# A change to a kernel

A Trainium2 kernel in raw Bass. Each change is traced through the code before it is run; then its result is given, and at the end why.

## The inputs

From the reference program:

~~~python
kernel_name = 'mk_adj_ffn_d1_adj_r2_1a37ab'
_drawn_inputs = setup_inputs
def setup_inputs(seed: int=0):
    np.random.seed(seed)
    _w = jnp.asarray
    def _rec_inputs():
        import jax
        import jax.numpy as jnp
        _gk = jax.random.key(seed)
        x = -0.0002422 + 1 * jax.random.normal(jax.random.fold_in(_gk, 1), (128, 128, 128), jnp.float32)
        _a = jax.random.bernoulli(jax.random.fold_in(_gk, 2), 0.125, (128, 128, 128))
        _a = jnp.logical_or(_a, jnp.swapaxes(_a, -1, -2))
        _a = jnp.logical_or(_a, jnp.eye(128, dtype=bool))
        adj = _a.astype(jnp.int32)
        return (x, adj)
    x, adj = _rec_inputs()
    def _L0_gnn_setup():
        import jax, jax.numpy as jnp
        import numpy as np
        NEG_INF = -9000000000000000.0
        LEAKY_SLOPE = 0.2
        key = jax.random.key(seed)
        k1, k2, k3, k4, k5, k6 = jax.random.split(key, 6)
        B, N, D = (256, 200, 128)
        hidden = jax.random.normal(k1, (B, N, D), dtype=jnp.float32)
        adj = jax.random.randint(k2, (B, N, N), 0, 5, dtype=jnp.int32)
        a0 = jax.random.normal(k3, (D,), dtype=jnp.float32)
        a1 = jax.random.normal(k4, (D,), dtype=jnp.float32)
        a2 = jax.random.normal(k5, (D,), dtype=jnp.float32)
        a3 = jax.random.normal(k6, (D,), dtype=jnp.float32)
        return {'hidden': hidden, 'adj': adj, 'a0': a0, 'a1': a1, 'a2': a2, 'a3': a3}
    _L0_gnn_all = _L0_gnn_setup()
    _L0_gnn_in = {k: v for k, v in _L0_gnn_all.items() if k in ('a0', 'a1', 'a2', 'a3')}
    del _L0_gnn_all
    def _L0_ffn_setup():
        import jax, jax.numpy as jnp
        import numpy as np
        D_MODEL = 128
        N_EXPERTS = 16
        HIDDEN = 256
        SCALE = 0.02
        key = jax.random.key(seed)
        ks = jax.random.split(key, 5)
        x = jax.random.normal(ks[0], (4, 4096, D_MODEL), dtype=jnp.float32)
        gate_w = jax.random.normal(ks[1], (D_MODEL, N_EXPERTS), dtype=jnp.float32) * SCALE
        gate_b = jnp.zeros((N_EXPERTS,), dtype=jnp.float32)
        w1 = jax.random.normal(ks[2], (N_EXPERTS, D_MODEL, HIDDEN), dtype=jnp.float32) * SCALE
        w2 = jax.random.normal(ks[3], (N_EXPERTS, D_MODEL, HIDDEN), dtype=jnp.float32) * SCALE
        w3 = jax.random.normal(ks[4], (N_EXPERTS, HIDDEN, D_MODEL), dtype=jnp.float32) * SCALE
        return {'x': x, 'gate_w': gate_w, 'gate_b': gate_b, 'w1': w1, 'w2': w2, 'w3': w3}
    _L0_ffn_all = _L0_ffn_setup()
    _L0_ffn_in = {k: v for k, v in _L0_ffn_all.items() if k in ('gate_w', 'gate_b', 'w1', 'w2', 'w3')}
    del _L0_ffn_all
    return {'x': x, 'adj': adj, 'L0_gnn_a0': _L0_gnn_in['a0'], 'L0_gnn_a1': _L0_gnn_in['a1'], 'L0_gnn_a2': _L0_gnn_in['a2'], 'L0_gnn_a3': _L0_gnn_in['a3'], 'L0_ffn_gate_w': _L0_ffn_in['gate_w'], 'L0_ffn_gate_b': _L0_ffn_in['gate_b'], 'L0_ffn_w1': _L0_ffn_in['w1'], 'L0_ffn_w2': _L0_ffn_in['w2'], 'L0_ffn_w3': _L0_ffn_in['w3']}
def setup_inputs(seed=0):
    import zlib
    import numpy as np
    out = dict(_drawn_inputs(seed))
    spreads = {'L0_ffn_gate_b': (0.0, 0.8)}
    factors = {'L0_ffn_gate_w': 8.0, 'L0_ffn_w1': 8.0, 'L0_ffn_w2': 8.0, 'L0_ffn_w3': 8.0}
    for name, (base, spread) in spreads.items():
        noise = np.random.default_rng([zlib.crc32(name.encode()), seed]).standard_normal(out[name].shape)
        drawn = base * np.exp(spread * noise) if base else spread * noise
        out[name] = jnp.asarray(drawn.astype(out[name].dtype))
    for name, factor in factors.items():
        out[name] = (out[name] * factor).astype(out[name].dtype)
    return out
~~~

## The kernel

This version passes the check below. Parts that the changes do not touch are left out, as marked.

~~~python
import concourse.bass as bass
from concourse import mybir
from contextlib import ExitStack
def gnn_then_moe(nc: bass.Bass, x, adj, a0, a1, a2, a3, gate_w, gate_b, w1, w2, w3, out):
    f32, bf16, i32, u32, u16 = (mybir.dt.float32, mybir.dt.bfloat16, mybir.dt.int32, mybir.dt.uint32,
                                mybir.dt.uint16)
    ALU, ACT, AX = mybir.AluOpType, mybir.ActivationFunctionType, mybir.AxisListType.X
    ds = bass.ds
    P = 128
    B, N, D = x.shape
    E, _, H = w1.shape
    K = 4
    T = 4
    G = B // T
    C = T * D
    TOP = 2
    EPS = 1e-5
    SLOPE = 0.2
    ROOT = 2.0 ** 28
    SQUARES = 2
    TOKENS = B * N
    HC = H // P
    ROW = D + 6
    ROW2 = ROW + D
    RSTD, SHIFT, G0, SLOT1, G1, DEST = range(D, ROW)
    GATE = [G0, G1]
    W2 = 2 * P
    EW = 2 * H + HC * D
    UNIT = 1024
    AREA = 18 * UNIT
    IDLE = AREA - 3 * W2
    ROWS = E // 2 * AREA
    UP = 2 * H
    S = 12
    SURE = (TOKENS - E * (W2 - 1)) // W2
    PAIRS = TOKENS // W2 - SURE
    TILES = SURE + E // 2 + PAIRS
    TURNS_EACH = TILES // S
    BITS = 18
    MARK = 1 << BITS
    NOWHERE = 1 << 26
    EARLY = G - 6
    EARLY_TURNS = (EARLY * T * P - E * (W2 - 1)) // W2 // S
    LAST = 5
    def spread(a, b):
        n, k = len(a) + len(b), len(a)
        return [a[(i + 1) * k // n - 1] if (i + 1) * k // n > i * k // n else b[i - i * k // n] for i in range(n)]
# ... lines 48 to 51 left out
    TILE = wholes[:first] + spread(mixed[:-LAST], spread(lones, wholes[first:])) + mixed[-LAST:]
    COPIES = [sum({"whole": 1, "lone": 0, "mixed": 2}[TILE[i][0]] for i in range(j % S, j + 1, S))
              for j in range(TILES)]
    HB, SB, XQ = 4, 6, 6
    T2 = 2 * T
    first_list = nc.dram_tensor("first_list", (ROWS, ROW), f32, kind="Internal").ap()
    second_list = nc.dram_tensor("second_list", (ROWS, ROW2), f32, kind="Internal").ap()
    x_v = x.rearrange("b n d -> n b d")
    adj_v = adj.rearrange("b n m -> n b m")
    table_row = nc.dram_tensor("table_row", (P, TOP), i32, kind="Internal").ap()
    out_rows = out.rearrange("b n d -> (b n) d")
    ctx = ExitStack()
    with ctx:
        def sb(name, shape, dt=f32):
            return ctx.enter_context(nc.sbuf_tensor(name, shape, dt))
        def pb(name, shape, dt=f32):
            return ctx.enter_context(nc.psum_tensor(name, shape, dt))
        def sem(name):
            return ctx.enter_context(nc.semaphore(name))
        X = sb("X", [P, XQ, C])
        wts = sb("wts", [P, E * EW])
        ident = sb("ident", [P, P])
# ... lines 74 to 97 left out
        x1T = sb("x1T", [P, C])
        mean = sb("mean", [P, P])
        gwc = sb("gwc", [P, E])
# ... lines 101 to 109 left out
        before = sb("before", [P, TOP * E], bf16)
# ... lines 111 to 176 left out
        TURNS = 4
# ... lines 178 to 182 left out
        bank = [pb(f"bank{i}", [P, 512]) for i in range(4)]
        psS = pb("psS", [P, T, K * D])
        psT, psE, psO, psL = bank
# ... lines 186 to 219 left out
        s_x1 = sem("s_x1")
        s_st2 = sem("s_st2")
        s_x1Tp = sem("s_x1Tp")
        s_x1T = sem("s_x1T")
        s_wmean = sem("s_wmean")
        s_gwc = sem("s_gwc")
        s_scaled = sem("s_scaled")
        s_L = sem("s_L")
        s_logit = sem("s_logit")
# ... lines 229 to 232 left out
        s_cum = sem("s_cum")
        s_tsum = sem("s_tsum")
        s_before = sem("s_before")
        s_hit = sem("s_hit")
# ... lines 237 to 271 left out
        CONSTS = 12
        AT = 2 * T * E
        def stage_v(p):
            return stage[:, p, :].rearrange("p (t c) -> p t c", t=T)
        def stage_pair(j):
            return stage[:, ds(2 * j % SB, 2), :].rearrange("p a (t c) -> p (a t) c", t=T)
        def wait(eng, s, value):
            if not isinstance(value, int) or value > 0:
                eng.wait_ge(s, value)
        def wait_apart(eng, *waits):
            waits = [(s, v if isinstance(v, int) else eng.snap(v)) for s, v in waits]
            eng.wait_ge(s_const, CONSTS)
            for s, value in waits:
                wait(eng, s, value)
        LAST_LAG = 6
        def steps(body):
            for s in range(-1, G + LAST_LAG):
                body(s, lambda lag: 0 <= s - lag < G)
        def to_send(s):
            if s < G + 2:
                return range(max(s - 7, 0), max(s - 6, 0))
            return {G + 2: range(0), G + 3: range(G - 4, G - 3), G + 4: range(G - 3, G - 2)}.get(s, range(G - 2, G))
        def pair(s, lag):
            return (s - lag) // 2 if 0 < s - lag < G and (s - lag) % 2 else None
        def norms(s):
            return slice(0 if s + 1 < G else 1, 2 if 0 <= s - 4 < G else 1)
        def tiles(eng, body, ahead, r, turns=1, between=None):
            first, end = r * TILES, (r + 1) * TILES
            def fixed(j):
                body(j // S, j % S, lambda d: first <= j + d < end)
# ... lines 302 to 306 left out
            with eng.Fori(at, last) as n:
                for u in range(S):
                    body(n, u, lambda d: True)
            for j in range(last * S, end + 1):
                fixed(j)
        def wait_in(eng, n, u, d):
            wait(eng, s_in[(u + d) % S], (n + (u + d) // S + 1) * 32)
        def done(eng, sems, n, u, d):
            wait(eng, sems[(u + d) % TURNS], n * (S // TURNS) + (u + d) // TURNS + 1)
        block = ctx.enter_context(nc.Block())
        @block.sync
        def _(sp):
            def load_x(g):
                wait(sp, s_x1, g - XQ + 1)
                sp.dma_start(X[:, g % XQ, :].rearrange("p (t d) -> p t d", t=T),
                             x_v[:, ds(g * T, T), :]).then_inc(s_x[g % XQ], 16)
            def load_adj(g):
                wait(sp, s_squares, g - 1)
                sp.dma_start(adjt[:, g % 2, :].rearrange("p (t d) -> p t d", t=T),
                             adj_v[:, ds(g * T, T), :]).then_inc(s_adj[g % 2], 16)
            def load_expert(e):
                sp.dma_start(wts[:, ds(e * EW, H)], w1[ds(e, 1), :, :].rearrange("e d h -> d (e h)")
                             ).then_inc(s_w, 16)
                sp.dma_start(wts[:, ds(e * EW + H, H)], w2[ds(e, 1), :, :].rearrange("e d h -> d (e h)")
                             ).then_inc(s_w, 16)
                sp.dma_start(wts[:, ds(e * EW + 2 * H, HC * D)].rearrange("p (c o) -> p c o", c=HC),
                             w3[ds(e, 1), :, :].rearrange("e (c p) o -> p (e c) o", p=P)).then_inc(s_w, 16)
# ... lines 334 to 352 left out
            def early_word(r, j):
                return sp.value_load(etable_i[0:1, ds(2 * j, 1)])
            def unit_word(r, i):
                return sp.value_load(table_i[0:1, ds(i, 1), r])
            def whole_word(r, j):
                return unit_word(r, 2 * j)
            def lone_word(r, e):
                return sp.value_load(lone_i[0:1, r, e:e + 1])
            def rows_of(word):
                return nc.s_assert_within(word & (MARK - 1), 0, ROWS - W2,
                                          skip_runtime_bounds_check_because="places lie in their area")
            def copy_weights(word, u, a):
                e = (word >> BITS) & (E - 1)
                sp.dma_start(we[:, u, a, :], wts[:, ds(e * EW, UP)]).then_inc(s_we[u], 16)
            LISTS = ((first_list, ROW), (second_list, ROW2))
            def load_rows(r, word, u, a):
                rows, width = LISTS[r]
                sp.dma_start(xin[:, u, a, 0:width], rows[ds(rows_of(word), P), :]).then_inc(s_in[u], 16)
            def load_whole(r, word, u):
                rows, width = LISTS[r]
                sp.dma_start(xin[:, u, :, 0:width],
                             rows[ds(rows_of(word), W2), :].rearrange("(k p) c -> p k c", p=P)
                             ).then_inc(s_in[u], 16)
                sp.sem_inc(s_in[u], 16)
                copy_weights(word, u, 0)
# ... lines 378 to 390 left out
            def load_whole_turns(r, word_of):
                with sp.Fori(r * TURNS_EACH + 1, r * TURNS_EACH + EARLY_TURNS) as n:
                    for u in range(S):
                        sp.wait_ge(s_z[u], n * 32)
                        sp.sem_inc(s_turn, 1)
                        load_whole(r, word_of(r, (n - r * TURNS_EACH) * S + u), u)
            for i in range(SB):
                sp.wait_ge(s_scat[i], len(range(i, EARLY, SB)) * T * 16)
            sp.wait_ge(s_w, 3 * E * 16)
            sp.wait_ge(s_etable, 1)
            for u in range(S):
                load_whole(0, early_word(0, u), u)
            load_whole_turns(0, early_word)
            for i in range(SB):
                sp.wait_ge(s_scat[i], len(range(i, G, SB)) * T * 16)
            sp.wait_ge(s_table, 16)
            sp.wait_ge(s_lone, 1)
# ... lines 408 to 429 left out
        def _(pool):
            nc.gpsimd.memset(ident[:, :], 0.0).then_inc(s_const2, 1)
            nc.gpsimd.memset(ones[:, :], 1.0).then_inc(s_const2, 1)
            nc.gpsimd.memset(minus_half[:, :, :], -0.5).then_inc(s_const, 1)
# ... lines 434 to 438 left out
            nc.gpsimd.iota(eiota[:, :], [[1, E]], base=0, channel_multiplier=0,
                           allow_small_or_imprecise_dtypes=True).then_inc(s_const, 1)
            nc.gpsimd.iota(tileno[:, :], [[0, 1]], base=0, channel_multiplier=1,
                           allow_small_or_imprecise_dtypes=True).then_inc(s_const, 1)
            nc.gpsimd.iota(entry[:, :], [[1, 3 * E]], base=0, channel_multiplier=0,
                           allow_small_or_imprecise_dtypes=True).then_inc(s_const2, 1)
            nc.gpsimd.iota(nine[:, :], [[9, E]], base=0, channel_multiplier=0,
                           allow_small_or_imprecise_dtypes=True).then_inc(s_const2, 1)
            nc.gpsimd.iota(odd[:, :], [[0, E // 2], [1, 2]], base=0, channel_multiplier=0,
                           allow_small_or_imprecise_dtypes=True).then_inc(s_const2, 1)
            nc.gpsimd.iota(dest[:, :], [[N, B]], base=0, channel_multiplier=1).then_inc(s_const, 1)
            nc.gpsimd.iota(parity_i[:, :], [[0, 1]], base=0, channel_multiplier=1).then_inc(s_par, 1)
            nc.gpsimd.memset(unit[:, :], 0.0).then_inc(s_const2, 1)
            pool.wait_ge(s_const2, 7)
            nc.gpsimd.memset(unit[0:1, :], float(UNIT)).then_inc(s_const, 1)
            nc.gpsimd.affine_select(out=ident[:, :], in_=ident[:, :], compare_op=ALU.not_equal, fill=1.0,
                                    base=0, pattern=[[-1, P]], channel_multiplier=1).then_inc(s_const, 1)
            nc.gpsimd.affine_select(out=lower[:, :], in_=ones[:, :], compare_op=ALU.is_gt, fill=0.0,
# ... lines 457 to 460 left out
            def send(g):
                pool.wait_ge(s_dest, 2 * g + 2)
                pool.wait_ge(s_slot, g // 2 + 1)
                pool.wait_ge(s_g2, g // 2 + 1)
                for t in range(T):
                    pool.indirect_dma_start(
                        first_list[:, :], bass.IndirectOffsetOnAxis(ap=slot[:, g % SB, t:t + 1], axis=0),
                        stage_v(g % SB)[:, t, :], None).then_inc(s_scat[g % SB], 16)
            def step(s, on):
                if on(5):
                    g = s - 5
                    wait(pool, s_scat[g % SB], g // SB * (T * 16))
                    pool.wait_ge(s_sh, s + 1)
                    nc.gpsimd.tensor_copy(stage_v(g % SB)[:, :, DEST].bitcast(i32), dest[:, ds(g * T, T)]
                                          ).then_inc(s_dest, 1)
                    nc.gpsimd.tensor_copy(stage_v(g % SB)[:, :, RSTD:SHIFT + 1], norm[:, (s + 1) % 2, 1, :, :]
                                          ).then_inc(s_dest, 1)
                if s < G + 4:
                    ln, b = norms(s), s % 2
                    wait(pool, s_st1, min(s + 2, G))
                    wait(pool, s_st2, s - 3)
                    nc.gpsimd.tensor_scalar(veps[:, b, ln, :], stats[:, b, ln, :, 2], 1.0 / D, EPS, ALU.mult, ALU.add
                                            ).then_inc(s_ve, 1)
                    wait(pool, s_sh, s + 1)
                    nc.gpsimd.tensor_scalar(negmean[:, ln, :], stats[:, b, ln, :, 1], -1.0, None, ALU.mult
                                            ).then_inc(s_neg, 1)
                    pool.wait_ge(s_ve, s + 2)
                    wait(pool, s_h, min(s, G))
                    wait(pool, s_scaled, s - 5)
                    wait(pool, s_dest, 2 * (s - 6) + 2)
                    nc.gpsimd.tensor_tensor(norm[:, b, ln, :, 0], veps[:, b, ln, :], minus_half[:, ln, :],
                                            ALU.pow).then_inc(s_rs, 1)
                    pool.wait_ge(s_rs, s + 2)
                    pool.wait_ge(s_neg, s + 2)
                    nc.gpsimd.tensor_tensor(norm[:, b, ln, :, 1], negmean[:, ln, :], norm[:, b, ln, :, 0], ALU.mult
                                            ).then_inc(s_sh, 1)
                if s == G + 3:
                    send(G - 5)
                if pair(s, 6) is not None:
                    j = pair(s, 6)
                    grp = stage_pair(j)
                    pool.wait_ge(s_g1, j + 1)
                    nc.gpsimd.tensor_tensor(grp[:, :, G1], e2[:, j % 2, :], grp[:, :, G0], ALU.mult
                                            ).then_inc(s_g2, 1)
                for g in to_send(s):
                    send(g)
            steps(step)
            def first_out(n, u, on):
                if on(-1):
                    done(pool, s_y, n, u, -1)
                    pool.sem_inc(s_turn2, 1)
                    u = (u - 1) % S
                    for k in range(2):
                        pool.indirect_dma_start(
                            second_list[:, :],
                            bass.IndirectOffsetOnAxis(ap=xin[:, u, k, SLOT1:SLOT1 + 1].bitcast(i32), axis=0),
                            xin[:, u, k, :], None, bounds_check=ROWS - 1, oob_is_err=False
                        ).then_inc(s_z[u], 16)
            def second_out(n, u, on):
                if on(-1):
                    done(pool, s_y, n, u, -1)
                    pool.sem_inc(s_turn2, 1)
                    u = (u - 1) % S
                    for k in range(2):
                        pool.indirect_dma_start(
                            out_rows[:, :],
                            bass.IndirectOffsetOnAxis(ap=xin[:, u, k, DEST:DEST + 1].bitcast(i32), axis=0),
                            xin[:, u, k, 0:D], None, bounds_check=TOKENS - 1, oob_is_err=False
                        ).then_inc(s_z[u], 16)
            tiles(pool, first_out, 0, 0)
            tiles(pool, second_out, 0, 1)
            for u in range(S):
                pool.wait_ge(s_z[u], len(range(u, TOP * TILES, S)) * 32)
        @block.scalar
        def _(act):
            act.wait_ge(s_const, CONSTS)
            nc.scalar.activation(unused[:, :], minus_half[:, 0, :], ACT.Exp)
            def step(s, on):
                b = s % 2
                if pair(s, 6) is not None:
                    j = pair(s, 6)
                    act.wait_ge(s_gap, j + 1)
                    wait(act, s_g2, j - 1)
                    nc.scalar.activation(e2[:, j % 2, :], gap[:, j % 2, :], ACT.Exp).then_inc(s_e2, 1)
                if on(0):
                    act.wait_ge(s_adj[s % 2], (s // 2 + 1) * 16)
                    wait(act, s_S, s - 1)
                    for k in range(SQUARES):
                        last = nc.scalar.activation(pen[:, s % 2, k, :], adjt[:, s % 2, :], ACT.Square,
                                                    scale=ROOT, bias=shift[:, k:k + 1])
                    last.then_inc(s_squares, 1)
                if s == 0:
                    act.wait_ge(s_small, 6 * 16)
                if on(0):
                    act.wait_ge(s_hTp, s + 1)
                    wait(act, s_S, s - 1)
                    nc.scalar.activation(hT[:, s % 2, :], psT[:, :], ACT.Copy)
                    for k in range(K):
                        last = nc.scalar.activation(hTa[s % 2][:, k, :], psT[:, :], ACT.Copy, scale=acol[:, k:k + 1])
                    last.then_inc(s_hT, 1)
                if on(2):
                    g, p = s - 2, s % 2
                    act.wait_ge(s_nm, g + 1)
                    wait(act, s_rinv, g - 1)
                    for t in range(T):
                        c = slice(t * D, (t + 1) * D)
                        last = nc.scalar.activation(prob[:, p, c], prob[:, p, c], ACT.Exp,
                                                    bias=negmax[:, p, t:t + 1],
                                                    accum_out=rowsum[:, p, t:t + 1])
                    last.then_inc(s_prob, 1)
                if on(-1):
                    g = s + 1
                    act.wait_ge(s_adj[g % 2], (g // 2 + 1) * 16)
                    wait(act, s_pen, g)
                    nc.scalar.activation(adjb, adjt[:, g % 2, :], ACT.Copy).then_inc(s_adjb, 1)
                if on(2):
                    g = s - 2
                    act.wait_ge(s_probTp, g + 1)
                    wait(act, s_O, g)
                    nc.scalar.activation(probT[:, :], psO[:, :], ACT.Copy).then_inc(s_probT, 1)
                if on(4):
                    g = s - 4
                    act.wait_ge(s_x1Tp, g + 1)
                    wait(act, s_L, g)
                    nc.scalar.activation(x1T[:, :], psE[:, :], ACT.Copy).then_inc(s_x1T, 1)
                if on(-1):
                    g = s + 1
                    act.wait_ge(s_sh, s + 2)
                    wait(act, s_O, g - HB + 1)
                    for t in range(T):
                        last = nc.scalar.activation(h[:, g % HB, t * D:(t + 1) * D], X[:, g % XQ, t * D:(t + 1) * D],
                                                    ACT.Identity, scale=norm[:, b, 0, t, 0:1],
                                                    bias=norm[:, b, 0, t, 1:2])
                    last.then_inc(s_h, 1)
            steps(step)
            def tile(n, u, on):
                w = u % 2
                if on(0):
                    done(act, s_hid, n, u, -2)
                    done(act, s_G, n, u, 0)
                    nc.scalar.activation(silu[:, w, :], psG[w], ACT.Silu).then_inc(s_silu[u % TURNS], 1)
                if on(1):
                    done(act, s_U, n, u, -1)
                    done(act, s_xTp, n, u, 1)
                    nc.scalar.activation(xT[:, 1 - w, :], psX[1 - w][:, 0:W2], ACT.Copy
                                         ).then_inc(s_xT[(u + 1) % TURNS], 1)
            def pad(r, rows, width, e):
                row = act.value_load(padrow[0:1, r, e:e + 1], min_val=0, max_val=ROWS - P)
                act.dma_start(rows[ds(row, P), :], padding[:, 0, 0:width]).then_inc(s_padded[r], 16)
# ... lines 610 to 627 left out
        def _(dve):
            v = nc.vector
            def constants():
# ... lines 631 to 636 left out
                for r in range(TOP):
                    v.tensor_tensor(base[:, r * E:(r + 1) * E], up[:, :], sign[:, r, 0, :], ALU.mult
                                    ).then_inc(s_base, 1)
                v.tensor_scalar(upr[:, :], up[:, :], float(UNIT), None, ALU.mult).then_inc(s_base, 1)
                dve.wait_ge(s_base, 6)
                for r in range(TOP):
# ... lines 643 to 650 left out
                v.tensor_copy(skip[:, 1, :], zeroE[:, :])
                v.tensor_scalar(mean[:, :], ident[:, :], 0.0, 1.0 / D, ALU.mult, ALU.add)
                v.tensor_scalar(minusb[:, :], ident[:, :], -1.0, None, ALU.mult).then_inc(s_base, 1)
            def places():
                dve.wait_ge(s_par, 1)
                dve.wait_ge(s_base, 9)
                link(v.tensor_scalar(parity_i[:, :], parity_i[:, :], 1, W2.bit_length() - 1, ALU.bitwise_and,
                                     ALU.logical_shift_left))
                v.tensor_scalar(swap[:, :], parity_i[:, :], -float(W2), None, ALU.add)
                link(v.scalar_tensor_tensor(nine[:, :], eiota[:, :], float(MARK), upr[:, :], ALU.mult, ALU.add))
                for r in range(TOP):
                    for a in (0, 1):
                        v.scalar_tensor_tensor(place[:, r, a, :], odd[:, :], swap[:, 0:1], nine[:, :], ALU.mult, ALU.add)
                    last = v.scalar_tensor_tensor(place[:, r, 2, :], odd[:, :], -float(P), nine[:, :], ALU.mult, ALU.add)
                link(last)
            links = [0]
            def link(ins):
                links[0] += 1
                ins.then_inc(s_mid, 1)
                dve.wait_ge(s_mid, links[0])
            def two_stats(b, ln, t, rows):
                return v.bn_stats(stats[:, b, ln, t:t + 2, :].rearrange("p t c -> p (t c)"), rows)
            def early_list():
# ... lines 674 to 680 left out
                link(v.tensor_tensor_scan(eupto[:, :], early[:, 0, :], zeroE[:, 0:E], 0.0, ALU.add, ALU.add))
                v.tensor_scalar(epast[:, :], eupto[:, :], tileno[:, 0:1], None, ALU.is_le)
                link(v.tensor_tensor(ebehind[:, :], eupto[:, :], early[:, 0, :], ALU.subtract))
                v.tensor_reduce(ewhich[:, :], epast[:, :], AX, ALU.add)
# ... lines 685 to 690 left out
            def step(s, on):
                if s == 0:
                    constants()
                if on(2):
# ... lines 695 to 697 left out
                    v.tensor_reduce(score.rearrange("p (t d) -> p t d", t=T),
                                    psS[:, :, :].rearrange("p t (k d) -> p t d k", k=K), AX, ALU.max
                                    ).then_inc(s_sel, 1)
                if on(3):
                    g, q = s - 3, (s - 3) % 2
                    dve.wait_ge(s_prob, g + 1)
                    v.reciprocal(rinv[:, q, :], rowsum[:, q, :]).then_inc(s_rinv, 1)
                if on(-1):
                    g = s + 1
                    dve.wait_ge(s_x[g % XQ], (g // XQ + 1) * 16)
                    wait(dve, s_sh, s)
                    for t in range(0, T, 2):
                        last = two_stats(s % 2, 0, t, X[:, g % XQ, t * D:(t + 2) * D].rearrange("p (t d) -> p d t", t=2))
                    last.then_inc(s_st1, 1)
                if on(2):
                    g, p = s - 2, s % 2
                    dve.wait_ge(s_sel, g + 1)
                    wait(dve, s_probTp, g - 1)
                    v.scalar_tensor_tensor(prob[:, p, :], score, SLOPE, score, ALU.mult, ALU.max
                                           ).then_inc(s_leaky, 1)
                if on(5):
                    g, h0 = s - 5, (s - 5) % 2
                    dve.wait_ge(s_L, g + 1)
                    dve.wait_ge(s_sh, s + 1)
                    wait(dve, s_logit, g)
                    v.tensor_tensor(scaled[:, :, :], psL[:, ds(h0 * T * E, T * E)].rearrange("p (t e) -> p t e", t=T),
                                    norm[:, (s + 1) % 2, 1, :, 0:1].to_broadcast([P, T, E]), ALU.mult
                                    ).then_inc(s_scaled, 1)
                if on(2):
                    g, p = s - 2, s % 2
                    dve.wait_ge(s_leaky, g + 1)
                    v.tensor_reduce(negmax[:, p, :], prob[:, p, :].rearrange("p (t d) -> p t d", t=T),
                                    AX, ALU.max, negate=True).then_inc(s_nm, 1)
                if on(5):
                    g = s - 5
                    dve.wait_ge(s_scaled, g + 1)
                    wait(dve, s_bestix, g)
                    v.tensor_tensor(logit[:, :, :], scaled[:, :, :],
                                    gbias[:, :].unsqueeze(1).to_broadcast([P, T, E]), ALU.add).then_inc(s_logit, 1)
                if pair(s, 6) is not None:
                    j = pair(s, 6)
                    q, grp = j % 2, stage_pair(j)
                    dve.wait_ge(s_e2, j + 1)
                    v.tensor_scalar(den[:, :], e2[:, q, :], 1.0, None, ALU.add).then_inc(s_den, 1)
                    dve.wait_ge(s_cum, j + 1)
                    dve.wait_ge(s_L, min(s - 4, G))
                    v.tensor_tensor(hit[:, :, :], psL[:, AT:AT + T2 * TOP * E].rearrange("p (t e) -> p t e", t=T2),
                                    onehot[:, q, :, :], ALU.mult).then_inc(s_hit, 1)
                    dve.wait_ge(s_tsum, j + 1)
                    v.tensor_tensor(before[:, :], before[:, :], takensum[:, :], ALU.add).then_inc(s_before, 1)
                    dve.wait_ge(s_den, j + 1)
                    for g in (2 * j, 2 * j + 1):
                        wait(dve, s_scat[g % SB], g // SB * (T * 16))
                    v.reciprocal(grp[:, :, G0], den[:, :]).then_inc(s_g1, 1)
                    dve.wait_ge(s_hit, j + 1)
                    with nc.allow_low_precision(reason="whole numbers under 2 ** 24"):
                        v.tensor_reduce(grp[:, :, SLOT1].bitcast(i32), hit[:, :, E:2 * E], AX, ALU.add,
                                        apply_absolute_value=True)
                        v.tensor_reduce(slot[:, ds(2 * j % SB, 2), :].rearrange("p a t -> p (a t)"),
                                        hit[:, :, 0:E], AX, ALU.add, apply_absolute_value=True).then_inc(s_slot, 1)
                if on(3):
                    g, q = s - 3, (s - 3) % 2
                    dve.wait_ge(s_O, g + 1)
                    dve.wait_ge(s_rinv, g + 1)
                    wait(dve, s_scat[g % SB], g // SB * (T * 16))
                    for t in range(T):
                        last = v.scalar_tensor_tensor(stage_v(g % SB)[:, t, 0:D], psO[:, t * D:(t + 1) * D],
                                                      rinv[:, q, t:t + 1], X[:, g % XQ, t * D:(t + 1) * D],
                                                      ALU.mult, ALU.add)
                    last.then_inc(s_x1, 1)
                if on(0):
                    dve.wait_ge(s_adjb, s + 1)
# ... lines 770 to 774 left out
                if on(3):
                    g = s - 3
                    dve.wait_ge(s_x1, g + 1)
                    wait(dve, s_sh, s + 1)
                    for t in range(0, T, 2):
                        last = two_stats((s + 1) % 2, 1, t,
                                         stage_v(g % SB)[:, t:t + 2, 0:D].rearrange("p t d -> p d t"))
                    last.then_inc(s_st2, 1)
                if on(5):
# ... lines 784 to 786 left out
                    for t in range(T):
                        last = v.max(best[:, h0 * T + t, :], logit[:, t, :])
                    last.then_inc(s_best, 1)
                    dve.wait_ge(s_best, g + 1)
                    for t in range(T):
                        last = v.max_index(bestix[:, h0 * T + t, :], best[:, h0 * T + t, :], logit[:, t, :])
                    last.then_inc(s_bestix, 1)
                if pair(s, 5) is not None:
                    j = pair(s, 5)
                    q = j % 2
                    v.tensor_tensor(gap[:, q, :], best[:, :, 1], best[:, :, 0], ALU.subtract).then_inc(s_gap, 1)
# ... lines 798 to 807 left out
                if s == 2:
                    dve.wait_ge(s_small, 6 * 16)
                    dve.wait_ge(s_wmean, 1)
                    v.tensor_tensor(gwc[:, :], gwt[:, :], psL[:, 0:E], ALU.subtract).then_inc(s_gwc, 1)
                if s == 3:
                    places()
# ... lines 814 to 819 left out
            dve.wait_ge(s_count, 1)
            total = psL[:, 0:TOP * E].rearrange("p (r e) -> p r e", r=TOP)
            v.tensor_copy(count[:, :, :], total)
            v.tensor_copy(count_i[:, :, :], total).then_inc(s_counted, 1)
            def lists(j):
                every = [P, TOP, 3 * E]
                first = (slice(None), slice(None), 0, slice(None))
                whole, unit_bits = W2.bit_length() - 1, P.bit_length() - 1
                if j == -2:
                    dve.wait_ge(s_counted, 1)
                    v.tensor_tensor(pads[:, :, :], count[:, :, :], sign[first], ALU.mult)
                    v.tensor_scalar(units_i[:, :, :], count_i[:, :, :], unit_bits, None, ALU.arith_shift_right)
                    v.tensor_scalar(half_i[:, :, :], count_i[:, :, :], unit_bits, 1, ALU.arith_shift_right,
                                    ALU.bitwise_and)
# ... lines 834 to 846 left out
                if j == 1:
                    v.tensor_scalar(left[:, :], eiota[0:1, 0:S], -2.0, upto[0:1, 0, 3 * E - 1:3 * E],
                                    ALU.mult, ALU.add)
                    v.tensor_scalar(past[:, :, :], upto[:, :, :], tileno[:, 0:1], None, ALU.is_le)
                    link(v.tensor_tensor(behind[:, :, :], upto[:, :, :], seq[:, :, :], ALU.subtract))
                if j == 2:
# ... lines 853 to 857 left out
                if j == 3:
                    v.tensor_scalar(real_i[:, :], left_f[:, :], float((TURNS_EACH - 1) * 32), None, ALU.add
                                    ).then_inc(s_real, 1)
                    v.tensor_scalar(idle[:, :], which[:, :], 3.0 * E - 0.5, None, ALU.is_gt)
                    v.tensor_tensor(mine[:, :, :], entry[:, :].unsqueeze(1).to_broadcast(every),
                                    which[:, :].unsqueeze(2).to_broadcast(every), ALU.is_equal)
# ... lines 864 to 875 left out
            def tile(r, n, u, on):
                w = u % 2
                if on(0):
# ... lines 879 to 881 left out
                    v.tensor_tensor(hid[:, w, :], silu[:, w, :], psU[w], ALU.mult).then_inc(s_hid[u % TURNS], 1)
                if on(2) and r == 0:
                    k = (u + 2) % S
                    wait_in(dve, n, u, 2)
                    for t in range(2):
                        last = v.tensor_scalar(xin[:, k, t, ROW:ROW2], xin[:, k, t, 0:D], xin[:, k, t, RSTD:RSTD + 1],
                                               xin[:, k, t, SHIFT:SHIFT + 1], ALU.mult, ALU.add)
                    last.then_inc(s_xn[k % TURNS], 1)
                if on(-1):
                    k = (u - 1) % S
                    done(dve, s_Y, n, u, -1)
                    for t in range(2):
                        at = xin[:, k, t, 0:D]
                        last = v.scalar_tensor_tensor(at, psY[1 - w][:, t * D:(t + 1) * D],
                                                      xin[:, k, t, GATE[r]:GATE[r] + 1], at, ALU.mult, ALU.add)
                    last.then_inc(s_y[k % TURNS], 1)
            tiles(dve, lambda n, u, on: tile(0, n, u, on), 2, 0, 1, lists)
            tiles(dve, lambda n, u, on: tile(1, n, u, on), 2, 1)
        @block.tensor
        def _(pe):
            mm = nc.tensor.matmul
            pe.wait_ge(s_const, CONSTS)
            def step(s, on):
                def turn_rows():
                    pe.wait_ge(s_h, s + 1)
                    wait(pe, s_hT, s)
                    for t in range(T):
                        last = nc.tensor.transpose(psT[:, t * D:(t + 1) * D], h[:, s % HB, t * D:(t + 1) * D],
                                                   ident[:, :])
                    last.then_inc(s_hTp, 1)
                if on(0) and s != 1:
                    turn_rows()
                if s == 0:
                    pe.wait_ge(s_small, 6 * 16)
                    pe.wait_ge(s_base, 9)
                    mm(psL[:, 0:E], mean[:, :], gwt[:, :], start=True, stop=True).then_inc(s_wmean, 1)
                if on(1):
                    g = s - 1
                    pe.wait_ge(s_hT, g + 1)
                    wait(pe, s_sel, g)
                    for t in range(T):
                        if s == 1 and t == T // 2:
                            turn_rows()
                        mm(psS[:, t, :], hT[:, g % 2, t * D:(t + 1) * D], hTa[g % 2][:, :, t * D:(t + 1) * D],
                           start=True, stop=False)
                    pe.wait_ge(s_pen, g + 1)
                    pe.wait_ge(s_squares, g + 1)
                    for t in range(T):
                        last = mm(psS[:, t, :], minusb[:, :], pen[:, g % 2, :, t * D:(t + 1) * D],
                                  start=False, stop=True)
                    last.then_inc(s_S, 1)
                if on(2):
                    g, p = s - 2, s % 2
                    pe.wait_ge(s_prob, g + 1)
                    wait(pe, s_x1, g)
                    for t in range(T):
                        last = nc.tensor.transpose(psO[:, t * D:(t + 1) * D], prob[:, p, t * D:(t + 1) * D],
                                                   ident[:, :])
                    last.then_inc(s_probTp, 1)
                if on(4):
                    g = s - 4
                    pe.wait_ge(s_x1, g + 1)
                    wait(pe, s_x1T, g)
                    for t in range(T):
                        last = nc.tensor.transpose(psE[:, t * D:(t + 1) * D], stage_v(g % SB)[:, t, 0:D],
                                                   ident[:, :])
                    last.then_inc(s_x1Tp, 1)
                if on(2):
                    g = s - 2
                    pe.wait_ge(s_probT, g + 1)
                    for t in range(T):
                        c = slice(t * D, (t + 1) * D)
                        last = mm(psO[:, c], probT[:, c], h[:, g % HB, c], start=True, stop=True)
                    last.then_inc(s_O, 1)
                if s == G + 2:
                    pe.wait_ge(s_etab, 1)
                    mm(psT[0:1, P:2 * P], etable[:, 0:1], ident[:, :], start=True, stop=True).then_inc(s_etabT, 1)
                if pair(s, 5) is not None:
                    j = pair(s, 5)
                    pe.wait_ge(s_oh, j + 1)
                    wait(pe, s_before, j)
                    if 2 * j == EARLY:
                        mm(psT[:, 0:E], ones[:, :], before[:, 0:E], start=True, stop=True).then_inc(s_ecount, 1)
                    wait(pe, s_hit, j)
                    LE = TOP * E
                    at = psL[:, AT:AT + T2 * LE].rearrange("p (t e) -> p t e", e=LE)
                    oh = onehot[:, j % 2, :, :]
                    mm(at, unit[:, :], base[:, :].unsqueeze(1).to_broadcast([P, T2, LE]), start=True, stop=False)
                    mm(at, lower[:, :], oh, start=False, stop=False)
                    for t in range(T2 - 1):
                        n = T2 - 1 - t
                        mm(at[:, t + 1:, :], ones[:, :], oh[:, t:t + 1, :].to_broadcast([P, n, LE]),
                           start=False, stop=False)
                    mm(at, ones[:, :], before[:, :].unsqueeze(1).to_broadcast([P, T2, LE]), start=False, stop=True
                       ).then_inc(s_cum, 1)
                if on(4):
                    g = s - 4
                    pe.wait_ge(s_x1T, g + 1)
                    pe.wait_ge(s_gwc, 1)
                    wait(pe, s_scaled, g)
                    wait(pe, s_hit, max(s - 5, 0) // 2)
                    for t in range(T):
                        c = (g % 2 * T + t) * E
                        last = mm(psL[:, c:c + E], x1T[:, t * D:(t + 1) * D], gwc[:, :],
                                  start=True, stop=True)
                    last.then_inc(s_L, 1)
            steps(step)
            pe.wait_ge(s_before, G // 2)
            pe.wait_ge(s_hit, G // 2)
            mm(psL[:, 0:TOP * E], ones[:, :], before[:, :], start=True, stop=True).then_inc(s_count, 1)
            def expert(word):
                return (word >> BITS) & (E - 1)
            def experts_early(r, j):
                return [expert(pe.value_load(etable_i[0:1, ds(2 * j, 1)]))] * 2
            def experts_whole(r, j):
                return [expert(pe.value_load(table_i[0:1, ds(2 * j, 1), r]))] * 2
            def experts_of(r, j):
                kind, i = TILE[j]
                if kind == "lone":
                    return [2 * i, 2 * i + 1]
                if kind == "mixed":
                    return [expert(pe.value_load(table_i[0:1, ds(2 * SURE + 2 * i + a, 1), r])) for a in range(2)]
                return (experts_whole if r or j >= EARLY_TURNS * S else experts_early)(r, i)
            def weights_whole(r, n, u):
                wait(pe, s_we[u], (r * COPIES[TILES - S + u] + n - r * TURNS_EACH + 1) * 16)
                return [(we[:, u, 0, :], slice(0, W2))]
            def weights_of(r, j):
                kind, i = TILE[j]
                u, halves = j % S, (slice(0, P), slice(P, W2))
                if kind == "whole":
                    wait(pe, s_we[u], (r * COPIES[TILES - S + u] + COPIES[j]) * 16)
                    return [(we[:, u, 0, :], slice(0, W2))]
                if kind == "mixed":
                    wait(pe, s_we[u], (r * COPIES[TILES - S + u] + COPIES[j]) * 16)
                    return [(we[:, u, a, :], halves[a]) for a in range(2)]
                return [(wts[:, e * EW:e * EW + UP], halves[a]) for a, e in enumerate((2 * i, 2 * i + 1))]
            def tile(r, n, u, weights, experts, ahead=True):
                w = u % 2
                if weights:
# ... lines 1021 to 1023 left out
                    for half, out, s_out in ((0, psG[w], s_G), (1, psU[w], s_U)):
                        for at, rows in parts:
                            for c in range(HC):
                                last = mm(out[:, c * W2 + rows.start:c * W2 + rows.stop],
                                          at[:, half * H + c * P:half * H + (c + 1) * P], xT[:, w, rows],
                                          start=True, stop=True)
                        last.then_inc(s_out[u % TURNS], 1)
                if experts:
                    e = experts()
                if ahead:
# ... lines 1034 to 1039 left out
                    for t in range(2):
                        last = nc.tensor.transpose(psX[1 - w][:, t * P:(t + 1) * P], xin[:, k, t, ROW:ROW2],
                                                   ident[:, :])
                    last.then_inc(s_xTp[k % TURNS], 1)
                if experts:
# ... lines 1045 to 1047 left out
                    for t in range(2):
                        for c in range(HC):
                            at = c * W2 + t * P
                            last = mm(psY[1 - w][:, t * D:(t + 1) * D], hid[:, 1 - w, at:at + P],
                                      wts[:, ds(e[t] * EW + (UP + c * D), D)],
                                      start=(c == 0), stop=(c == HC - 1))
                    last.then_inc(s_Y[k % TURNS], 1)
            def tile_at(r, j):
                tile(r, r * TURNS_EACH + j // S, j % S,
                     (lambda: weights_of(r, j)) if 0 <= j < TILES else None,
                     (lambda: experts_of(r, j - 1)) if j > 0 else None, j + 1 < TILES)
            for r in range(TOP):
                experts_first = experts_whole if r else experts_early
                tile_at(r, -1)
                for j in range(S):
                    tile_at(r, j)
                    if r == 0 and j == 2:
                        pe.wait_ge(s_counted, 1)
                with pe.Fori(r * TURNS_EACH + 1, r * TURNS_EACH + EARLY_TURNS) as n:
# ... lines 1067 to 1073 left out
_INS = ['x', 'adj', 'L0_gnn_a0', 'L0_gnn_a1', 'L0_gnn_a2', 'L0_gnn_a3', 'L0_ffn_gate_w', 'L0_ffn_gate_b',
        'L0_ffn_w1', 'L0_ffn_w2', 'L0_ffn_w3']
_OUTS = [((128, 128, 128), 'float32')]
def kernel(**inputs):
# ... lines 1078 to 1083 left out
    for name in _INS:
        a = _np.ascontiguousarray(inputs[name])
        arrays[f"in_{name}_dram"] = a
        args.append(nc.dram_tensor(f"in_{name}_dram", a.shape, _mybir.dt.from_np(a.dtype), kind="ExternalInput").ap())
    for i, (shape, dtype) in enumerate(_OUTS):
        dt = _mybir.dt.from_np(_np.dtype(dtype))
        args.append(nc.dram_tensor(f"out_{i}_dram", shape, dt, kind="ExternalOutput").ap())
# ... lines 1091 to 1095 left out
~~~

## The check

Each version is built for the chip and then run in the instruction-level simulator with its race detector on. The run must end, and the outputs must be finite and agree with the reference within bounds. A version can fail by a data race, a semaphore race, a deadlock, NaN or inf, wrong values, a read of memory that it has not written, or a refusal by the build. The simulator fills memory that was never written with NaN and refuses most reads of bytes that still belong to an earlier tile.

## Change 1, to the kernel above

~~~diff
--- before.py
+++ after.py
@@ -536,6 +536,11 @@
             act.wait_ge(s_const, CONSTS)
             nc.scalar.activation(unused[:, :], minus_half[:, 0, :], ACT.Exp)
             def step(s, on):
+                def copy_x1():
+                    g = s - 4
+                    act.wait_ge(s_x1Tp, g + 1)
+                    wait(act, s_L, g)
+                    nc.scalar.activation(x1T[:, :], psE[:, :], ACT.Copy).then_inc(s_x1T, 1)
                 b = s % 2
                 if pair(s, 6) is not None:
                     j = pair(s, 6)
@@ -573,16 +578,15 @@
                     act.wait_ge(s_adj[g % 2], (g // 2 + 1) * 16)
                     wait(act, s_pen, g)
                     nc.scalar.activation(adjb, adjt[:, g % 2, :], ACT.Copy).then_inc(s_adjb, 1)
+                if s > G and on(4):
+                    copy_x1()
                 if on(2):
                     g = s - 2
                     act.wait_ge(s_probTp, g + 1)
                     wait(act, s_O, g)
                     nc.scalar.activation(probT[:, :], psO[:, :], ACT.Copy).then_inc(s_probT, 1)
-                if on(4):
-                    g = s - 4
-                    act.wait_ge(s_x1Tp, g + 1)
-                    wait(act, s_L, g)
-                    nc.scalar.activation(x1T[:, :], psE[:, :], ACT.Copy).then_inc(s_x1T, 1)
+                if s <= G and on(4):
+                    copy_x1()
                 if on(-1):
                     g = s + 1
                     act.wait_ge(s_sh, s + 2)
@@ -909,6 +913,25 @@
                         last = nc.tensor.transpose(psT[:, t * D:(t + 1) * D], h[:, s % HB, t * D:(t + 1) * D],
                                                    ident[:, :])
                     last.then_inc(s_hTp, 1)
+                def turn_x1():
+                    g = s - 4
+                    pe.wait_ge(s_x1, g + 1)
+                    wait(pe, s_x1T, g)
+                    for t in range(T):
+                        last = nc.tensor.transpose(psE[:, t * D:(t + 1) * D], stage_v(g % SB)[:, t, 0:D],
+                                                   ident[:, :])
+                    last.then_inc(s_x1Tp, 1)
+                def gates():
+                    g = s - 4
+                    pe.wait_ge(s_x1T, g + 1)
+                    pe.wait_ge(s_gwc, 1)
+                    wait(pe, s_scaled, g)
+                    wait(pe, s_hit, max(s - 5, 0) // 2)
+                    for t in range(T):
+                        c = (g % 2 * T + t) * E
+                        last = mm(psL[:, c:c + E], x1T[:, t * D:(t + 1) * D], gwc[:, :],
+                                  start=True, stop=True)
+                    last.then_inc(s_L, 1)
                 if on(0) and s != 1:
                     turn_rows()
                 if s == 0:
@@ -930,6 +953,9 @@
                         last = mm(psS[:, t, :], minusb[:, :], pen[:, g % 2, :, t * D:(t + 1) * D],
                                   start=False, stop=True)
                     last.then_inc(s_S, 1)
+                if s > G and on(4):
+                    turn_x1()
+                    gates()
                 if on(2):
                     g, p = s - 2, s % 2
                     pe.wait_ge(s_prob, g + 1)
@@ -938,14 +964,8 @@
                         last = nc.tensor.transpose(psO[:, t * D:(t + 1) * D], prob[:, p, t * D:(t + 1) * D],
                                                    ident[:, :])
                     last.then_inc(s_probTp, 1)
-                if on(4):
-                    g = s - 4
-                    pe.wait_ge(s_x1, g + 1)
-                    wait(pe, s_x1T, g)
-                    for t in range(T):
-                        last = nc.tensor.transpose(psE[:, t * D:(t + 1) * D], stage_v(g % SB)[:, t, 0:D],
-                                                   ident[:, :])
-                    last.then_inc(s_x1Tp, 1)
+                if s <= G and on(4):
+                    turn_x1()
                 if on(2):
                     g = s - 2
                     pe.wait_ge(s_probT, g + 1)
@@ -974,17 +994,8 @@
                            start=False, stop=False)
                     mm(at, ones[:, :], before[:, :].unsqueeze(1).to_broadcast([P, T2, LE]), start=False, stop=True
                        ).then_inc(s_cum, 1)
-                if on(4):
-                    g = s - 4
-                    pe.wait_ge(s_x1T, g + 1)
-                    pe.wait_ge(s_gwc, 1)
-                    wait(pe, s_scaled, g)
-                    wait(pe, s_hit, max(s - 5, 0) // 2)
-                    for t in range(T):
-                        c = (g % 2 * T + t) * E
-                        last = mm(psL[:, c:c + E], x1T[:, t * D:(t + 1) * D], gwc[:, :],
-                                  start=True, stop=True)
-                    last.then_inc(s_L, 1)
+                if s <= G and on(4):
+                    gates()
             steps(step)
             pe.wait_ge(s_before, G // 2)
             pe.wait_ge(s_hit, G // 2)
~~~

### Trace

**Step 1. Hunks.**
- ACT `copy_x1()`: the psE to x1T copy is wrapped (`s_x1Tp`, `s_L`, `s_x1T`), text unchanged.
- ACT placement: for `s > G` it runs before the probT copy, otherwise at the old place.
- PE `turn_x1()` wraps the stage to psE transposes (`s_x1`, `s_x1T`, `s_x1Tp`). `gates()` wraps the x1T × gwc matmuls into psL columns 0..127 (`s_x1T`, `s_gwc`, `s_scaled`, `s_hit`, `s_L`).
- PE placement: for `s > G` both run before the psO transposes, otherwise at their old places. The late `gates()` used to follow the `s_etabT` matmul and the `s_cum` group.

**Step 2. Which trips move.** G = 128/4 = 32. `on(4)` with `s > 32` holds for s = 33, 34, 35 (g = 29, 30, 31). `on(2)` holds up to s = 33. `pair(s, 5)` needs s even: s = 34 gives j = 14, s = 36 gives j = 15. So s = 33 moves past the psO and probT work, s = 34 moves past the cum group for j = 14, and s = 35 moves past nothing. For s = -1 through 32 the order is the old one; a middle trip such as s = 16 is identical.

**Step 3. Names and bytes.** The helpers compute `g = s - 4` from the `s` of the enclosing step. At s = 33, `stage_v(29 % 6)` was written by the DVE at step 32 under `s_x1` = 30, and `pe.wait_ge(s_x1, g + 1)` asks for 30. x1T is written by ACT before `s_x1T` reaches 30, which `gates()` awaits. All waits travelled with their instructions. Operands are unchanged, so legality does not change.

**Step 4. Does s = 33 deadlock?** PE `gates()` needs `s_x1T` 30, `s_scaled` 29 and `s_hit` 28//2 = 14, now before it makes `s_probTp` 32.
- ACT reaches `copy_x1` after its prob exponentials, which need `s_nm` 32 from DVE step 33.
- In DVE step 33, leaky asks `s_probTp` for only g-1 = 30, which PE gave by step 31. Scaled g = 28 asks `s_L` 29 from PE step 32.
- Hit j = 13 asks `s_e2` 14 (first thing in ACT step 33), `s_cum` 14 (PE step 32) and `s_L` min(29, 32) = 29.

None of these printed waits asks for a PE event later than the moved `gates()`. Line 695 to 697 waits are left out; the score reads psS, whose `s_S` 32 came at PE step 32. No cycle appears here.

**Step 5. psE and psO at s = 33.** `turn_x1` waits `s_x1T` 29, so the psE read for g = 28 is over. psE and psO are separate banks, and the psO transposes keep `wait(pe, s_x1, g)` with 31. ACT's copy of psE waits `s_x1Tp` 30. These accesses are ordered.

**Step 6. psL at s = 33.** There is no cum group in this step. Old reads of psL are scaled g = 28, covered by `s_scaled` 29, and hit j = 13, covered by `s_hit` 14. Closed by `wait(pe, s_hit, max(s - 5, 0) // 2)`.

**Step 7. s = 34, progress.** `gates()` for g = 30 asks `s_x1` 31 through `turn_x1`, `s_x1T` 31, `s_scaled` 30 and `s_hit` 14. DVE step 34 makes `s_scaled` 30 after `s_L` 30 (PE step 33) and `s_sh` 35 (Pool step 33, which asks `s_st2` 30 and `s_scaled` 28). PE then goes to the cum group, which asks `s_oh` 15, `s_before` 14 and `s_hit` 14. It also runs on printed waits without a cycle.

**Step 8. s = 34, the psL bank.** psL is one `[P, 512]` fp32 bank of 2 KiB. The gates write columns 0..127 and the cum group writes 128..383 on all 128 partitions. Before the change, PE order was cum j = 14, then gates g = 30 with `s_L` = 31. Matmuls complete in program order, so `s_L` = 31 also told a reader that cum was over. Now `s_L` = 31 fires before the cum matmuls.

The next DVE reader is scaled for g = 30 in DVE step 35. It reads `psL[:, ds(h0 * T * E, T * E)]` with h0 = 30 % 2 = 0, columns 0..63. Its waits are:
- `dve.wait_ge(s_L, g + 1)`: 31, met by the gates alone.
- `dve.wait_ge(s_sh, s + 1)`: 36, from Pool step 34.
- `wait(dve, s_logit, g)`: 30, DVE's own earlier step.

**Step 9. Does `s_sh` 36 imply cum j = 14 indirectly?** Pool step 34 asks `s_st1` 32, `s_st2` 31, `s_h` 32, `s_scaled` 29 and `s_dest` 58. `pair(34, 6)` is None because 28 is even, and Pool's step 33 work asks `s_g1` 14, which rests on j = 13. None of these depends on `s_cum` 15. DVE's own wait for `s_cum` 15 stands in `pair(35, 6)`, after scaled in the step.

**Step 10. Does cum wait for scaled g = 30?** Cum j = 14 asks `s_before` 14 and `s_hit` 14, both from DVE step 33, and `s_oh` 15. The lines incrementing `s_oh` are left out, apparently among those after `gap` in step 34. Even so, placing `s_oh` after scaled g = 30 would need it in step 35, and hit j = 14, which reads `onehot`, is itself in step 35 between scaled and later work. At best that would be an order by an unseen line; the printed `pair(s, 5)` selection block belongs to step 34. On that placement, PE starts ten cum matmuls just as DVE passes from step 34 to scaled in step 35.

**Step 11. Does disjointness of columns save it?** No. The Trainium skill's PSUM page says that a TensorE write and a VectorE access in the same bank and 32-partition quadrant collide even at disjoint columns, so guarding must go by bank. Both use all four quadrants. The kernel guards that way elsewhere: hit waits on `s_L` although it reads only the cum columns.

**Step 12. Remaining trips.** At s = 35, gates g = 31 ask `s_hit` 15 and `s_scaled` 31; hit j = 14 needs `s_cum` 15, already produced in PE step 34, so it progresses. At s = 36 cum j = 15 follows `s_oh` 16 of a later DVE step. Accumulation flags are safe: the cum group opens and closes between gates groups on the same queue.

**Step 13. Weighing.** Values would likely be right and no deadlock is found. The one fault is at s = 34: PE's cum j = 14 writes psL while DVE's scaled g = 30 reads the same bank, with no ordering in either direction on the printed lines. The forecast is a data race of the PSUM bank kind.

Verdict before the run: it fails with a data race (chance of passing: 10 in 100).

### Result

The version failed with a data race.

~~~text
PsumBankConflict: PSUM bank conflict (core 0): DVE READ(bank3) and the earlier PE WRITE(bank3) both use PSUM bank 3, partitions 0-31, and nothing orders them: the earlier instruction is PE instruction #1041 and engine DVE is only synchronized with PE instructions through #1031.
Prior Instruction I-11782 :  PE Matmult out=[dt.float32@bank3_set+128:[[512, 128], [1, 256]]] in=[dt.bfloat16@before_set:[[32, 128], [0, 8], [1, 32]], dt.bfloat16@ones_set:[[128, 128], [1, 128]]] start_tensor_calc=False stop_tensor_calc=True tile_size=(128, 128) tile_position=(0, 0)  update:S[s_cum]++1
Current Instruction I-9469 : DVE TensorTensor wait:S[s_logit]>=30 out=[dt.float32@scaled_set:[[64, 128], [1, 64]]] in=[dt.float32@bank3_set:[[512, 128], [1, 64]], dt.float32@norm_set+8:[[32, 128], [2, 4], [0, 16]]] op=AluOpType.mult  update:S[s_scaled]++1
~~~

## Trying a fix

Step 8 found this: the DVE TensorTensor waiting `s_logit` 30 is scaled g = 30, and PE #1041, updating `s_cum`, closes cum j = 14. Bank 3 is psL. DVE needs `s_cum` 15; waiting there lets `gates()` stay early.

~~~diff
--- before.py
+++ after.py
@@ -723,4 +723,5 @@
                     g, h0 = s - 5, (s - 5) % 2
                     dve.wait_ge(s_L, g + 1)
+                    wait(dve, s_cum, (s - 5) // 2)
                     dve.wait_ge(s_sh, s + 1)
                     wait(dve, s_logit, g)
~~~

At s = 35 scaled now waits for `s_cum` 15, so cum j = 14 has ended before psL is read. At s = 36 the count stays 15, since cum j = 15 likely needs a later `s_oh`. Before the change `s_L` 31 already implied this count, so no new cycle is expected. At other steps `s_L` still implies it. The remaining risk is a left-out reader that relied on the late `s_L`, perhaps around psT. Chance of passing: 90 in 100.

The patched version passed the check.

The run confirms that the read of psL is now ordered; the patched version was not run on a chip. The patch cures the fault. Only `s_cum` 15 at s = 35 adds order, since `s_L` covers the other counts. It puts scaled g = 30 after cum j = 14, the order that held before the change. By the printed code, placing `gates()` after the cum group at s = 34 would order the read too; that was not run. For s = 36 the forecast guessed at the left-out `s_oh` lines; the race detector reported nothing there.

## Why change 1 failed

The deciding rule comes from the Trainium skill's PSUM page: two engines that access one bank and quadrant at the same time collide, even at disjoint columns. Before the change, PE's program order protected the read: the cum group stood before the matmul that raises `s_L`. By the same page, overlapping accesses on a chip raise `PSUM_COLLISION` and can return wrong read data. A chip was not run.

The trace in hindsight. Step 8 decided it, with steps 9 and 11. The ten matmuls, `s_sh` 36, `s_dest` 58, `s_hit` 14 and `s_cum` 15 recount correctly.

Step 7 skips something in "PE then goes to the cum group". At s = G + 2 = 34 the `s_etab` wait and the `psT` matmul come first. Its progress claim thus also rests on the unprinted `s_etab` producer. Step 2 is incomplete in the same place: at s = 34 the moved work passes this wait and matmul as well as the cum group.

Step 10 rested on the left-out `s_oh` lines, and step 4 set aside the left-out score waits. The result settles step 10's doubt: nothing ordered the pair. The patched version passes with the same moves, so the simulator met no deadlock from them.

To carry over. When matmuls are moved ahead of another group in the same PSUM bank, list every read or write of that bank and those quadrants by another engine that waits on the moved group's semaphore, and check whether only queue order behind that semaphore kept it apart from the other group, even at disjoint columns.
